# Weight staging in the projection phases: more staging rooms borrowed from working buffers, later weight waits on TensorE

A Trainium2 kernel in raw Bass, reviewed for correctness before it was run.

## The reference

~~~python
import numpy as np
import jax
import jax.numpy as jnp
def _softmax(x, axis=-1):
    return jax.nn.softmax(x, axis=axis)
def _gelu(x):
    return jax.nn.gelu(x, approximate=True)
def _silu(x):
    return jax.nn.silu(x)
def _sigmoid(x):
    return jax.nn.sigmoid(x)
def _layernorm(x, axis=-1, eps=1e-05):
    m = jnp.mean(x, axis=axis, keepdims=True)
    v = jnp.var(x, axis=axis, keepdims=True)
    return (x - m) / jnp.sqrt(v + eps)
def _scatter_add(tgt, idx, src, axis=0):
    return tgt.at[idx].add(src)
def _segment_sum(src, seg, n):
    return jax.ops.segment_sum(src, seg, n)
kernel_name = 'mk_xattn_seq_d2_seqx_r4_ddf4c1'
def setup_inputs(seed: int=0):
    np.random.seed(seed)
    _w = jnp.asarray
    def _rec_inputs():
        import jax
        import jax.numpy as jnp
        _rk = jax.random.key(seed)
        x = 7.22e-05 + 1 * jax.random.normal(jax.random.fold_in(_rk, 1), (4, 512, 256), jnp.float32)
        _lenS = 512 - jax.random.randint(jax.random.fold_in(_rk, 7), (4,), 0, max(1, 512 // 4) + 1, jnp.int32)
        _lenS2 = 1601 - jax.random.randint(jax.random.fold_in(_rk, 8), (4,), 0, max(1, 1601 // 4) + 1, jnp.int32)
        _ctx_768P = jax.random.normal(jax.random.fold_in(_rk, 11), (4, 16, 192), jnp.float32)
        _ctx_768c = jax.random.dirichlet(jax.random.fold_in(_rk, 511), 0.3 * jnp.ones((16,), jnp.float32), (4, 1601))
        _ctx_768t = jnp.einsum('bsk,bkd->bsd', _ctx_768c, _ctx_768P)
        _ctx_768t = _ctx_768t * jax.lax.rsqrt(jnp.mean(jnp.square(_ctx_768t)) + 1e-12) * 0.953939
        ctx_768 = 0.000651243 + 0.998673 * (_ctx_768t + 0.3 * jax.random.normal(jax.random.fold_in(_rk, 611), (4, 1601, 192), jnp.float32))
        return (x, ctx_768)
    x, ctx_768 = _rec_inputs()
    def _L0_xattn_setup():
        import jax, jax.numpy as jnp
        import numpy as np
        HEADS = 16
        D_HEAD = 64
        EPS = 1e-05
        def _ln(x, g, b):
            m = jnp.mean(x, axis=-1, keepdims=True)
            v = jnp.var(x, axis=-1, keepdims=True)
            return (x - m) * jax.lax.rsqrt(v + EPS) * g + b
        def _attn(xq, xc, Wq, Wk, Wv, Wo, bo):
            B, N, _ = xq.shape
            S = xc.shape[1]
            q = (xq @ Wq).reshape(B, N, HEADS, D_HEAD)
            k = (xc @ Wk).reshape(B, S, HEADS, D_HEAD)
            v = (xc @ Wv).reshape(B, S, HEADS, D_HEAD)
            scale = D_HEAD ** (-0.5)
            scores = jnp.einsum('bnhd,bshd->bhns', q, k) * scale
            attn = jax.nn.softmax(scores, axis=-1)
            out = jnp.einsum('bhns,bshd->bnhd', attn, v).reshape(B, N, HEADS * D_HEAD)
            return out @ Wo + bo
        def _geglu_ff(x, Wp, bp, Wf, bf):
            h = x @ Wp + bp
            a, gate = jnp.split(h, 2, axis=-1)
            return a * jax.nn.gelu(gate, approximate=False) @ Wf + bf
        key = jax.random.key(seed)
        ks = jax.random.split(key, 16)
        dim, ctx, inner, ffin = (256, 192, HEADS * D_HEAD, 4 * 256)
        def w(k, i, o):
            return jax.random.normal(k, (i, o), jnp.float32) * i ** (-0.5)
        inp = {'x': jax.random.normal(ks[0], (4, 512, dim), jnp.float32), 'context': jax.random.normal(ks[1], (4, 77, ctx), jnp.float32), 'Wq1': w(ks[2], dim, inner), 'Wk1': w(ks[3], dim, inner), 'Wv1': w(ks[4], dim, inner), 'Wo1': w(ks[5], inner, dim), 'bo1': jnp.zeros((dim,), jnp.float32), 'Wq2': w(ks[6], dim, inner), 'Wk2': w(ks[7], ctx, inner), 'Wv2': w(ks[8], ctx, inner), 'Wo2': w(ks[9], inner, dim), 'bo2': jnp.zeros((dim,), jnp.float32), 'Wp': w(ks[10], dim, 2 * ffin), 'bp': jnp.zeros((2 * ffin,), jnp.float32), 'Wf': w(ks[11], ffin, dim), 'bf': jnp.zeros((dim,), jnp.float32), 'g1': jnp.ones((dim,), jnp.float32), 'b1': jnp.zeros((dim,), jnp.float32), 'g2': jnp.ones((dim,), jnp.float32), 'b2': jnp.zeros((dim,), jnp.float32), 'g3': jnp.ones((dim,), jnp.float32), 'b3': jnp.zeros((dim,), jnp.float32)}
        return inp
    _L0_xattn_all = _L0_xattn_setup()
    _L0_xattn_in = {k: v for k, v in _L0_xattn_all.items() if k in ('Wq1', 'Wk1', 'Wv1', 'Wo1', 'bo1', 'Wq2', 'Wk2', 'Wv2', 'Wo2', 'bo2', 'Wp', 'bp', 'Wf', 'bf', 'g1', 'b1', 'g2', 'b2', 'g3', 'b3')}
    del _L0_xattn_all
    def _L1_xattn_setup():
        import jax, jax.numpy as jnp
        import numpy as np
        EPS = 1e-05
        def _ln(x, g, b):
            m = jnp.mean(x, axis=-1, keepdims=True)
            v = jnp.var(x, axis=-1, keepdims=True)
            return (x - m) * jax.lax.rsqrt(v + EPS) * g + b
        def _attn(x, ctx, wq, wk, wv, wo, bo, num_heads):
            B, T, _ = x.shape
            S = ctx.shape[1]
            E = wq.shape[1]
            hd = E // num_heads
            q = (x @ wq).reshape(B, T, num_heads, hd)
            k = (ctx @ wk).reshape(B, S, num_heads, hd)
            v = (ctx @ wv).reshape(B, S, num_heads, hd)
            scores = jnp.einsum('bthd,bshd->bhts', q, k) / np.sqrt(hd).astype(x.dtype)
            p = jax.nn.softmax(scores, axis=-1)
            o = jnp.einsum('bhts,bshd->bthd', p, v).reshape(B, T, E)
            return o @ wo + bo
        def _ffn(x, w1, b1, w2, b2):
            h = jax.nn.gelu(x @ w1 + b1, approximate=False)
            return h @ w2 + b2
        key = jax.random.key(seed)
        H, CD, FF = (256, 192, 1024)
        ks = jax.random.split(key, 20)
        s = 0.02
        inp = {'x': jax.random.normal(ks[0], (4, 256, H), jnp.float32), 'context': jax.random.normal(ks[1], (4, 77, CD), jnp.float32), 'sq_w': jax.random.normal(ks[2], (H, H), jnp.float32) * s, 'sk_w': jax.random.normal(ks[3], (H, H), jnp.float32) * s, 'sv_w': jax.random.normal(ks[4], (H, H), jnp.float32) * s, 'so_w': jax.random.normal(ks[5], (H, H), jnp.float32) * s, 'so_b': jnp.zeros((H,), jnp.float32), 'cq_w': jax.random.normal(ks[6], (H, H), jnp.float32) * s, 'ck_w': jax.random.normal(ks[7], (CD, H), jnp.float32) * s, 'cv_w': jax.random.normal(ks[8], (CD, H), jnp.float32) * s, 'co_w': jax.random.normal(ks[9], (H, H), jnp.float32) * s, 'co_b': jnp.zeros((H,), jnp.float32), 'n1_g': jnp.ones((H,), jnp.float32), 'n1_b': jnp.zeros((H,), jnp.float32), 'n2_g': jnp.ones((H,), jnp.float32), 'n2_b': jnp.zeros((H,), jnp.float32), 'n3_g': jnp.ones((H,), jnp.float32), 'n3_b': jnp.zeros((H,), jnp.float32), 'n4_g': jnp.ones((H,), jnp.float32), 'n4_b': jnp.zeros((H,), jnp.float32), 'f1_w1': jax.random.normal(ks[10], (H, FF), jnp.float32) * s, 'f1_b1': jnp.zeros((FF,), jnp.float32), 'f1_w2': jax.random.normal(ks[11], (FF, H), jnp.float32) * s, 'f1_b2': jnp.zeros((H,), jnp.float32), 'f2_w1': jax.random.normal(ks[12], (H, FF), jnp.float32) * s, 'f2_b1': jnp.zeros((FF,), jnp.float32), 'f2_w2': jax.random.normal(ks[13], (FF, H), jnp.float32) * s, 'f2_b2': jnp.zeros((H,), jnp.float32)}
        return inp
    _L1_xattn_all = _L1_xattn_setup()
    _L1_xattn_in = {k: v for k, v in _L1_xattn_all.items() if k in ('sq_w', 'sk_w', 'sv_w', 'so_w', 'so_b', 'cq_w', 'ck_w', 'cv_w', 'co_w', 'co_b', 'n1_g', 'n1_b', 'n2_g', 'n2_b', 'n3_g', 'n3_b', 'n4_g', 'n4_b', 'f1_w1', 'f1_b1', 'f1_w2', 'f1_b2', 'f2_w1', 'f2_b1', 'f2_w2', 'f2_b2')}
    del _L1_xattn_all
    return {'x': x, 'ctx_768': ctx_768, 'L0_xattn_Wq1': _L0_xattn_in['Wq1'], 'L0_xattn_Wk1': _L0_xattn_in['Wk1'], 'L0_xattn_Wv1': _L0_xattn_in['Wv1'], 'L0_xattn_Wo1': _L0_xattn_in['Wo1'], 'L0_xattn_bo1': _L0_xattn_in['bo1'], 'L0_xattn_Wq2': _L0_xattn_in['Wq2'], 'L0_xattn_Wk2': _L0_xattn_in['Wk2'], 'L0_xattn_Wv2': _L0_xattn_in['Wv2'], 'L0_xattn_Wo2': _L0_xattn_in['Wo2'], 'L0_xattn_bo2': _L0_xattn_in['bo2'], 'L0_xattn_Wp': _L0_xattn_in['Wp'], 'L0_xattn_bp': _L0_xattn_in['bp'], 'L0_xattn_Wf': _L0_xattn_in['Wf'], 'L0_xattn_bf': _L0_xattn_in['bf'], 'L0_xattn_g1': _L0_xattn_in['g1'], 'L0_xattn_b1': _L0_xattn_in['b1'], 'L0_xattn_g2': _L0_xattn_in['g2'], 'L0_xattn_b2': _L0_xattn_in['b2'], 'L0_xattn_g3': _L0_xattn_in['g3'], 'L0_xattn_b3': _L0_xattn_in['b3'], 'L1_xattn_sq_w': _L1_xattn_in['sq_w'], 'L1_xattn_sk_w': _L1_xattn_in['sk_w'], 'L1_xattn_sv_w': _L1_xattn_in['sv_w'], 'L1_xattn_so_w': _L1_xattn_in['so_w'], 'L1_xattn_so_b': _L1_xattn_in['so_b'], 'L1_xattn_cq_w': _L1_xattn_in['cq_w'], 'L1_xattn_ck_w': _L1_xattn_in['ck_w'], 'L1_xattn_cv_w': _L1_xattn_in['cv_w'], 'L1_xattn_co_w': _L1_xattn_in['co_w'], 'L1_xattn_co_b': _L1_xattn_in['co_b'], 'L1_xattn_n1_g': _L1_xattn_in['n1_g'], 'L1_xattn_n1_b': _L1_xattn_in['n1_b'], 'L1_xattn_n2_g': _L1_xattn_in['n2_g'], 'L1_xattn_n2_b': _L1_xattn_in['n2_b'], 'L1_xattn_n3_g': _L1_xattn_in['n3_g'], 'L1_xattn_n3_b': _L1_xattn_in['n3_b'], 'L1_xattn_n4_g': _L1_xattn_in['n4_g'], 'L1_xattn_n4_b': _L1_xattn_in['n4_b'], 'L1_xattn_f1_w1': _L1_xattn_in['f1_w1'], 'L1_xattn_f1_b1': _L1_xattn_in['f1_b1'], 'L1_xattn_f1_w2': _L1_xattn_in['f1_w2'], 'L1_xattn_f1_b2': _L1_xattn_in['f1_b2'], 'L1_xattn_f2_w1': _L1_xattn_in['f2_w1'], 'L1_xattn_f2_b1': _L1_xattn_in['f2_b1'], 'L1_xattn_f2_w2': _L1_xattn_in['f2_w2'], 'L1_xattn_f2_b2': _L1_xattn_in['f2_b2']}
def reference(x, ctx_768, L0_xattn_Wq1, L0_xattn_Wk1, L0_xattn_Wv1, L0_xattn_Wo1, L0_xattn_bo1, L0_xattn_Wq2, L0_xattn_Wk2, L0_xattn_Wv2, L0_xattn_Wo2, L0_xattn_bo2, L0_xattn_Wp, L0_xattn_bp, L0_xattn_Wf, L0_xattn_bf, L0_xattn_g1, L0_xattn_b1, L0_xattn_g2, L0_xattn_b2, L0_xattn_g3, L0_xattn_b3, L1_xattn_sq_w, L1_xattn_sk_w, L1_xattn_sv_w, L1_xattn_so_w, L1_xattn_so_b, L1_xattn_cq_w, L1_xattn_ck_w, L1_xattn_cv_w, L1_xattn_co_w, L1_xattn_co_b, L1_xattn_n1_g, L1_xattn_n1_b, L1_xattn_n2_g, L1_xattn_n2_b, L1_xattn_n3_g, L1_xattn_n3_b, L1_xattn_n4_g, L1_xattn_n4_b, L1_xattn_f1_w1, L1_xattn_f1_b1, L1_xattn_f1_w2, L1_xattn_f1_b2, L1_xattn_f2_w1, L1_xattn_f2_b1, L1_xattn_f2_w2, L1_xattn_f2_b2):
    import jax
    import jax.numpy as jnp
    def _L0_xattn_ref(x, context, Wq1, Wk1, Wv1, Wo1, bo1, Wq2, Wk2, Wv2, Wo2, bo2, Wp, bp, Wf, bf, g1, b1, g2, b2, g3, b3):
        import jax, jax.numpy as jnp
        import numpy as np
        HEADS = 16
        D_HEAD = 64
        EPS = 1e-05
        def _ln(x, g, b):
            m = jnp.mean(x, axis=-1, keepdims=True)
            v = jnp.var(x, axis=-1, keepdims=True)
            return (x - m) * jax.lax.rsqrt(v + EPS) * g + b
        def _attn(xq, xc, Wq, Wk, Wv, Wo, bo):
            B, N, _ = xq.shape
            S = xc.shape[1]
            q = (xq @ Wq).reshape(B, N, HEADS, D_HEAD)
            k = (xc @ Wk).reshape(B, S, HEADS, D_HEAD)
            v = (xc @ Wv).reshape(B, S, HEADS, D_HEAD)
            scale = D_HEAD ** (-0.5)
            scores = jnp.einsum('bnhd,bshd->bhns', q, k) * scale
            attn = jax.nn.softmax(scores, axis=-1)
            out = jnp.einsum('bhns,bshd->bnhd', attn, v).reshape(B, N, HEADS * D_HEAD)
            return out @ Wo + bo
        def _geglu_ff(x, Wp, bp, Wf, bf):
            h = x @ Wp + bp
            a, gate = jnp.split(h, 2, axis=-1)
            return a * jax.nn.gelu(gate, approximate=False) @ Wf + bf
        x = _attn(_ln(x, g1, b1), _ln(x, g1, b1), Wq1, Wk1, Wv1, Wo1, bo1) + x
        x = _attn(_ln(x, g2, b2), context, Wq2, Wk2, Wv2, Wo2, bo2) + x
        x = _geglu_ff(_ln(x, g3, b3), Wp, bp, Wf, bf) + x
        return x
    def _L1_xattn_ref(x, context, sq_w, sk_w, sv_w, so_w, so_b, cq_w, ck_w, cv_w, co_w, co_b, n1_g, n1_b, n2_g, n2_b, n3_g, n3_b, n4_g, n4_b, f1_w1, f1_b1, f1_w2, f1_b2, f2_w1, f2_b1, f2_w2, f2_b2):
        import jax, jax.numpy as jnp
        import numpy as np
        EPS = 1e-05
        def _ln(x, g, b):
            m = jnp.mean(x, axis=-1, keepdims=True)
            v = jnp.var(x, axis=-1, keepdims=True)
            return (x - m) * jax.lax.rsqrt(v + EPS) * g + b
        def _attn(x, ctx, wq, wk, wv, wo, bo, num_heads):
            B, T, _ = x.shape
            S = ctx.shape[1]
            E = wq.shape[1]
            hd = E // num_heads
            q = (x @ wq).reshape(B, T, num_heads, hd)
            k = (ctx @ wk).reshape(B, S, num_heads, hd)
            v = (ctx @ wv).reshape(B, S, num_heads, hd)
            scores = jnp.einsum('bthd,bshd->bhts', q, k) / np.sqrt(hd).astype(x.dtype)
            p = jax.nn.softmax(scores, axis=-1)
            o = jnp.einsum('bhts,bshd->bthd', p, v).reshape(B, T, E)
            return o @ wo + bo
        def _ffn(x, w1, b1, w2, b2):
            h = jax.nn.gelu(x @ w1 + b1, approximate=False)
            return h @ w2 + b2
        NUM_HEADS = 16
        x = _attn(_ln(x, n1_g, n1_b), _ln(x, n1_g, n1_b), sq_w, sk_w, sv_w, so_w, so_b, NUM_HEADS) + x
        x = _ffn(_ln(x, n2_g, n2_b), f1_w1, f1_b1, f1_w2, f1_b2) + x
        x = _attn(_ln(x, n3_g, n3_b), context, cq_w, ck_w, cv_w, co_w, co_b, NUM_HEADS) + x
        x = _ffn(_ln(x, n4_g, n4_b), f2_w1, f2_b1, f2_w2, f2_b2) + x
        return x
    x = _L0_xattn_ref(x, ctx_768, L0_xattn_Wq1, L0_xattn_Wk1, L0_xattn_Wv1, L0_xattn_Wo1, L0_xattn_bo1, L0_xattn_Wq2, L0_xattn_Wk2, L0_xattn_Wv2, L0_xattn_Wo2, L0_xattn_bo2, L0_xattn_Wp, L0_xattn_bp, L0_xattn_Wf, L0_xattn_bf, L0_xattn_g1, L0_xattn_b1, L0_xattn_g2, L0_xattn_b2, L0_xattn_g3, L0_xattn_b3)
    x = _L1_xattn_ref(x, ctx_768, L1_xattn_sq_w, L1_xattn_sk_w, L1_xattn_sv_w, L1_xattn_so_w, L1_xattn_so_b, L1_xattn_cq_w, L1_xattn_ck_w, L1_xattn_cv_w, L1_xattn_co_w, L1_xattn_co_b, L1_xattn_n1_g, L1_xattn_n1_b, L1_xattn_n2_g, L1_xattn_n2_b, L1_xattn_n3_g, L1_xattn_n3_b, L1_xattn_n4_g, L1_xattn_n4_b, L1_xattn_f1_w1, L1_xattn_f1_b1, L1_xattn_f1_w2, L1_xattn_f1_b2, L1_xattn_f2_w1, L1_xattn_f2_b1, L1_xattn_f2_w2, L1_xattn_f2_b2)
    return x
_drawn_inputs = setup_inputs
def setup_inputs(seed=0):
    import zlib
    import numpy as np
    out = dict(_drawn_inputs(seed))
    spreads = {'L0_xattn_bo1': (0.0, 0.1),
     'L0_xattn_bo2': (0.0, 0.1),
     'L0_xattn_bp': (0.0, 0.1),
     'L0_xattn_bf': (0.0, 0.1),
     'L0_xattn_g1': (1.0, 0.2),
     'L0_xattn_b1': (0.0, 0.1),
     'L0_xattn_g2': (1.0, 0.2),
     'L0_xattn_b2': (0.0, 0.408),
     'L0_xattn_g3': (1.0, 0.2),
     'L0_xattn_b3': (0.0, 0.1),
     'L1_xattn_so_b': (0.0, 0.1),
     'L1_xattn_co_b': (0.0, 0.1),
     'L1_xattn_n1_g': (1.0, 0.6),
     'L1_xattn_n1_b': (0.0, 0.8),
     'L1_xattn_n2_g': (1.0, 0.6),
     'L1_xattn_n2_b': (0.0, 0.8),
     'L1_xattn_n3_g': (1.0, 0.6),
     'L1_xattn_n3_b': (0.0, 0.8),
     'L1_xattn_n4_g': (1.0, 0.6),
     'L1_xattn_n4_b': (0.0, 0.8),
     'L1_xattn_f1_b1': (0.0, 0.322),
     'L1_xattn_f1_b2': (0.0, 0.1),
     'L1_xattn_f2_b1': (0.0, 0.323),
     'L1_xattn_f2_b2': (0.0, 0.1)}
    factors = {'L1_xattn_sq_w': 8.0, 'L1_xattn_sk_w': 8.0, 'L1_xattn_cq_w': 8.0, 'L1_xattn_ck_w': 8.0}
    for name, (base, spread) in spreads.items():
        noise = np.random.default_rng([zlib.crc32(name.encode()), seed]).standard_normal(out[name].shape)
        drawn = base * np.exp(spread * noise) if base else spread * noise
        out[name] = jnp.asarray(drawn.astype(out[name].dtype))
    for name, factor in factors.items():
        out[name] = (out[name] * factor).astype(out[name].dtype)
    return out
~~~

## The kernel before

This version passed the check below.

Parts that the change does not touch are left out, as marked.

~~~python
from contextlib import ExitStack
import concourse.bass as bass
from concourse import mybir
F32 = mybir.dt.float32
F32R = mybir.dt.float32r
ALU = mybir.AluOpType
ACT = mybir.ActivationFunctionType
AX = mybir.AxisListType
P = 128
B = 4
NQ = 512
DIM = 256
KT = DIM // P
CTX = 192
CP = CTX // 2
SC = 1601
SCP = SC + 1
HEADS = 16
FF = 1024
FT = FF // P
EPS = 1e-5
BANK = 512
class Attention:
# ... lines 24 to 40 left out
    def chunk_rows(self, c):
        return min(P, self.keys - c * P)
    def pair(self, cp):
        return [c for c in (2 * cp, 2 * cp + 1) if c < self.NC]
SELF0 = Attention("self0", 0, NQ, False)
CROSS0 = Attention("cross0", 0, SC, True)
SELF1 = Attention("self1", 1, NQ, False)
CROSS1 = Attention("cross1", 1, SC, True)
VECTORS = [("L0_xattn_bo1", 2), ("L0_xattn_bo2", 2), ("L0_xattn_bp", 16), ("L0_xattn_bf", 2),
# ... lines 50 to 58 left out
NVEC = _n
def words(ap):
    return ap.bitcast(F32) if ap.dtype == F32R else ap
class Program:
    def __init__(self, nc, ins, out, keep):
        self.nc, self.ins, self.out, self.keep = nc, ins, out, keep
        self.phase_sems, self.old_sems, self.handles, self.old_handles = ExitStack(), ExitStack(), [], []
        def dram(name, shape, dt):
            return nc.dram_tensor(name, shape, dt, kind="Internal").ap()
# ... lines 68 to 81 left out
    def sbuf(self, name, shape, dt):
        return self.keep.enter_context(self.nc.sbuf_tensor(name, shape, dt))
    def sem(self, name):
        handle = self.phase_sems.enter_context(self.nc.semaphore(name))
        self.handles.append(handle)
        return handle
    def start_phase(self):
        self.old_sems.close()
# ... lines 90 to 94 left out
    def vcol(self, name, t):
        at = VEC_AT[name] + t
        return self.vec[:, at:at + 1]
def setup_phase(pr):
    nc = pr.nc
    pr.start_phase()
    vec_loaded, const_step = pr.sem("vec_loaded"), pr.sem("const_step")
    ctx_loaded = [pr.sem(f"ctx_loaded{s}") for s in range(2)]
    hi_done, lo_done = pr.sem("ctx_hi_done"), pr.sem("ctx_lo_done")
    stored = [pr.sem(f"ctx_stored{s}") for s in range(2)]
    with ExitStack() as st:
        raw = st.enter_context(nc.sbuf_tensor("ctx_raw", [CP, 2, 2 * SCP], F32))
        hi = st.enter_context(nc.sbuf_tensor("ctx_hi_sb", [CP, 2, 2 * SCP], F32R))
        lo = st.enter_context(nc.sbuf_tensor("ctx_lo_sb", [CP, 2, 2 * SCP], F32R))
# ... lines 109 to 152 left out
                nc.vector.tensor_tensor(lo[:, b % 2, :], raw[:, b % 2, :], hi[:, b % 2, :].bitcast(F32),
                                        ALU.subtract).then_inc(lo_done, 1)
def project_phase(pr, name, after=None, ff=None, attn=None, x_in=None, x_out=None):
    nc = pr.nc
    pr.start_phase()
    n_ln = (ff is not None) + (attn is not None)
    geglu = ff is not None and ff[0] == "geglu"
    a = attn[0] if attn else None
    qt = a.inner // P if attn else 0
    kcols = ([(0, NQ)] if not a.cross else [(0, 402), (402, 400), (802, 400), (1202, 400)]) if attn else []
    vhalf = a.inner // min(a.inner, BANK) if attn else 0
    vw = a.inner // vhalf if attn else 0
    at, ND = {}, 0
    for part, n in (("after", KT * bool(after)), ("ln_ff", 2 * bool(ff)), ("ff_a", FT * geglu),
                    ("ff_out", KT * bool(ff)), ("ln_attn", 2 * bool(attn)), ("q", qt), ("k", qt * len(kcols))):
        at[part] = ND
        ND += n
    N_GATE = FT if ff else 0
    NA = N_GATE + (a.NC * vhalf if attn else 0)
    x_final = (at["ff_out"] if ff else at["after"]) + KT
    NSPLIT = qt * (1 + len(kcols))
    NV = a.NC if attn else 0
    LN_DVE, LN_ACT = 3, 3
    uses = [(NSPLIT - s + 3) // 4 for s in range(4)]
    v_uses = [(NV - s + 1) // 2 for s in range(2)]
    def sem(what):
        return pr.sem(f"{name}_{what}")
    w_raw = [sem(f"w_raw{s}") for s in range(2)]
    w_hi, w_split = sem("w_hi"), sem("w_split")
    x_loaded, o_loaded, c_loaded, x_stored = sem("x_loaded"), sem("o_loaded"), sem("c_loaded"), sem("x_stored")
    d_tile, d_read, a_tile, a_read = sem("d_tile"), sem("d_read"), sem("a_tile"), sem("a_read")
    ln_dve, ln_act, u_hi, u_lo, hi_done = sem("ln_dve"), sem("ln_act"), sem("u_hi"), sem("u_lo"), sem("hi_done")
    split_stored = [sem(f"split_stored{s}") for s in range(4)]
    pad_done = sem("pad_done")
    v_stored = [sem(f"v_stored{s}") for s in range(2)]
    with ExitStack() as st:
        def sb(what, shape, dt=F32):
            return st.enter_context(nc.sbuf_tensor(f"{name}_{what}", shape, dt))
        weights = []
        def weight(which, p, t, n):
            pair = [sb(f"{which}_{h}", [p, t, n], F32R) for h in ("hi", "lo")]
            weights.append((which, pair[0], pair[1], p, t, n))
            return pair
        if after:
            ko = after[0].groups_b
            wo = weight(after[1], P, ko, DIM)
        if ff:
            w1 = weight(ff[3], P, KT, FF * (1 + geglu))
            w2 = weight(ff[5], P, FT, DIM)
        if attn:
            kp_, ktl = (CP, 2) if a.cross else (P, KT)
            wq = weight(attn[3], P, KT, a.inner)
            wk = weight(attn[4], kp_, ktl, a.inner)
            wv = weight(attn[5], kp_, ktl, a.inner)
        x = sb("x", [P, KT, NQ])
        if n_ln:
            xc, sq, ud = sb("xc", [P, KT, NQ]), sb("sq", [P, KT, NQ]), sb("ud", [P, KT, NQ])
            var, dev = sb("var", [P, NQ]), sb("dev", [P, NQ])
            z = [sb(f"z_{h}", [P, KT, NQ], F32R) for h in ("hi", "lo")]
        if after:
            o = [sb(f"o_{h}", [P, ko, NQ], F32R) for h in ("hi", "lo")]
        if ff:
            u = [sb(f"u_{h}", [P, FT, NQ], F32R) for h in ("hi", "lo")]
            gate = sb("gate", [P, 2, NQ])
            uf = sb("uf", [P, 2, NQ]) if geglu else gate
        if attn:
            sp_hi, sp_lo = sb("split_hi", [P, 4, NQ], F32R), sb("split_lo", [P, 4, NQ], F32R)
            v_sb = sb("v_sb", [P, 2, a.groups_b * P])
            if a.cross:
                c = [sb(f"c_{h}", [CP, 2, SCP], F32R) for h in ("hi", "lo")]
        wtmp = sb("w_tmp", [P, 2, 1024])
        ps = st.enter_context(nc.psum_tensor(f"{name}_ps", [P, 8, BANK], F32))
        block = st.enter_context(nc.Block())
        pieces = []
        for which, hi, lo, p, t, n in weights:
            src = pr.ins[which].rearrange("(t p) n -> p t n", p=p)
            step = max(1, 1024 // n)
            for t0 in range(0, t, step):
                for n0 in range(0, n, 1024):
                    n1 = min(n, n0 + 1024)
                    t1 = min(t, t0 + step)
                    pieces.append((src[:, t0:t1, n0:n1], hi[:, t0:t1, n0:n1], lo[:, t0:t1, n0:n1],
                                   p, t1 - t0, n1 - n0))
        def raw_piece(i):
            _, _, _, p, t, n = pieces[i]
            return wtmp[0:p, i % 2, 0:t * n].rearrange("p (t n) -> p t n", t=t)
        def product3(pe, out, w, wsl, y, ysl, kts, first=True):
            n = 0
            for kt in range(kts):
                for wi, yi in ((0, 0), (0, 1), (1, 0)):
                    last = nc.tensor.matmul(out, w[wi][(slice(None), kt) + wsl], y[yi][(slice(None), kt) + ysl],
                                            start=(n == 0), stop=(n == 3 * kts - 1))
                    n += 1
            return last
        @block.sync
        def _(sp):
            def load_x(b):
                sp.dma_start(x[:], x_in[bass.ds(b, 1)].rearrange("b p t n -> (b p) t n")).then_inc(x_loaded, 16)
            def load_o(b):
                for h in range(2):
                    sp.dma_start(words(o[h][:]), pr.o[after[0].name][h][bass.ds(b * ko, ko)]
                                 .rearrange("g p n -> p g n")).then_inc(o_loaded, 16)
            def load_context(b):
                for h, src in enumerate((pr.ctx_hi, pr.ctx_lo)):
                    sp.dma_start(words(c[h][:]), src[bass.ds(b, 1)].rearrange("b p t s -> (b p) t s"))\
                        .then_inc(c_loaded, 16)
            def rows_of(scr, b, m, c0, w):
                flat = scr.rearrange("(b g) r s -> b (g r) s", b=B)
                return flat[bass.ds(b, 1), m * P:(m + 1) * P, c0:c0 + w].rearrange("b r s -> (b r) s")
            def store_split(b, n, scr, m, c0, w):
                sp.wait_ge(d_read, 1 + b * ND + at["q"] + n + 1)
                for part, src in zip(scr, (sp_hi, sp_lo)):
                    sp.dma_start(rows_of(part, b, m, c0, w), words(src[:, n % 4, 0:w]))\
                        .then_inc(split_stored[n % 4], 16)
            def element(b, more):
                sp.wait_ge(d_read, 1 + b * ND + (at["ln_attn"] + 1 if attn else x_final))
                if x_out is not None:
                    sp.dma_start(x_out[bass.ds(b, 1)].rearrange("b p t n -> (b p) t n"), x[:])\
                        .then_inc(x_stored, 16)
                if more:
                    if after:
                        load_o(b + 1)
                    if x_out is not None:
                        sp.wait_ge(x_stored, 16 * (b + 1))
                    load_x(b + 1)
                if attn:
                    for m in range(qt):
                        store_split(b, m, pr.q[a.name], m, 0, NQ)
                    for m in range(qt):
                        for n, (c0, w) in enumerate(kcols):
                            store_split(b, qt + m * len(kcols) + n, pr.k[a.name], m, c0, w)
                    for ch in range(NV):
                        sp.wait_ge(a_read, 1 + b * NA + N_GATE + (ch + 1) * vhalf)
                        r = a.chunk_rows(ch)
                        dst = pr.v[a.name][bass.ds(b * a.groups_b, a.groups_b), 0:r, ch, :]
                        sp.dma_start(dst.rearrange("g p m -> p g m"),
                                     v_sb[0:r, ch % 2, :].rearrange("p (g m) -> p g m", m=P))\
                            .then_inc(v_stored[ch % 2], 16)
                    if more and a.cross:
                        load_context(b + 1)
            for stored in split_stored + v_stored:
                sp.sem_inc(stored, 1)
            load_x(0)
            if after:
                load_o(0)
            if attn and a.cross:
                load_context(0)
            for i, piece in enumerate(pieces):
                if i >= 2:
                    sp.wait_ge(w_split, i - 1)
                sp.dma_start(raw_piece(i), piece[0]).then_inc(w_raw[i % 2], 16)
            with sp.Fori(0, B - 1, 1) as b:
                element(b, True)
            element(B - 1, False)
            if x_out is not None:
                sp.wait_ge(x_stored, 16 * B)
            if attn:
                for s in range(4):
                    if uses[s]:
                        sp.wait_ge(split_stored[s], 1 + 32 * B * uses[s])
                for s in range(2):
                    sp.wait_ge(v_stored[s], 1 + 16 * B * v_uses[s])
        @block.gpsimd
        def _(pool):
            pr.clear_old(pool)
            if attn and a.layer == 1:
                pad = v_sb[:].rearrange("p s (h m) -> p (s h) m", m=32)
                nc.gpsimd.memset(pad[:, :, 16:32], 0.0).then_inc(pad_done, 1)
                pool.wait_ge(pad_done, 1)
                nc.gpsimd.memset(pad[:, :, 16:17], 1.0).then_inc(pad_done, 1)
        @block.tensor
        def _(pe):
            pe.wait_ge(w_split, len(pieces))
            with pe.Fori(0, B, 1) as b:
                d = 0
                ac = 0
                def d_bank():
                    pe.wait_ge(d_read, 1 + b * ND + max(d - 3, 0))
                    return ps[:, d % 4, :]
                def a_bank():
                    pe.wait_ge(a_read, 1 + b * NA + max(ac - 3, 0))
                    return ps[:, 4 + ac % 4, :]
                ln = 0
                def mean_and_var():
                    nonlocal d, ln
                    base = (b * n_ln + ln) * LN_DVE
                    for what, src in ((0, x), (1, sq)):
                        if what:
                            pe.wait_ge(ln_act, (b * n_ln + ln) * LN_ACT + 1)
                        out = d_bank()
                        for kt in range(KT):
                            last = nc.tensor.matmul(out, pr.mean_ones[:], src[:, kt, :],
                                                    start=(kt == 0), stop=(kt == KT - 1))
                        last.then_inc(d_tile, 1)
                        d += 1
                    pe.wait_ge(ln_dve, base + LN_DVE)
                    ln += 1
                pe.wait_ge(x_loaded, 16 * (b + 1))
                if after:
                    pe.wait_ge(o_loaded, 32 * (b + 1))
                    for m in range(KT):
                        product3(pe, d_bank(), wo, (slice(m * P, (m + 1) * P),), o, (slice(None),), ko)\
                            .then_inc(d_tile, 1)
                        d += 1
                    pe.wait_ge(d_read, 1 + b * ND + d)
                if ff:
                    mean_and_var()
                    for m in range(FT):
                        g0 = FF * geglu + m * P
                        product3(pe, a_bank(), w1, (slice(g0, g0 + P),), z, (slice(None),), KT)\
                            .then_inc(a_tile, 1)
                        ac += 1
                        if geglu:
                            product3(pe, d_bank(), w1, (slice(m * P, (m + 1) * P),), z, (slice(None),), KT)\
                                .then_inc(d_tile, 1)
                            d += 1
                    pe.wait_ge(u_lo, 1 + (b + 1) * FT)
                    for m in range(KT):
                        product3(pe, d_bank(), w2, (slice(m * P, (m + 1) * P),), u, (slice(None),), FT)\
                            .then_inc(d_tile, 1)
                        d += 1
                    if attn:
                        pe.wait_ge(d_read, 1 + b * ND + d)
                if attn:
                    mean_and_var()
                    for m in range(qt):
                        product3(pe, d_bank(), wq, (slice(m * P, (m + 1) * P),), z, (slice(None),), KT)\
                            .then_inc(d_tile, 1)
                        d += 1
                    src, kts = (c, 2) if a.cross else (z, KT)
                    if a.cross:
                        pe.wait_ge(c_loaded, 32 * (b + 1))
                    for m in range(qt):
                        for c0, w in kcols:
                            product3(pe, d_bank()[:, 0:w], wk, (slice(m * P, (m + 1) * P),), src,
                                     (slice(c0, c0 + w),), kts).then_inc(d_tile, 1)
                            d += 1
                    for ch in range(NV):
                        r = a.chunk_rows(ch)
                        for hf in range(vhalf):
                            product3(pe, a_bank()[0:r, 0:vw], src, (slice(ch * P, ch * P + r),), wv,
                                     (slice(hf * vw, (hf + 1) * vw),), kts).then_inc(a_tile, 1)
                            ac += 1
                assert (d, ac) == (ND, NA)
        @block.scalar
        def _(act):
            for i in range(len(pieces)):
                act.wait_ge(w_raw[i % 2], 16 * (i // 2 + 1))
                nc.scalar.copy(pieces[i][1], raw_piece(i)).then_inc(w_hi, 1)
            act.sem_inc(a_read, 1)
            with act.Fori(0, B, 1) as b:
                d = ac = ln = 0
                def layernorm_act(gain):
                    nonlocal d, ln
                    act.wait_ge(d_read, 1 + b * ND + d + 1)
                    nc.scalar.activation(sq[:], xc[:], ACT.Square).then_inc(ln_act, 1)
                    act.wait_ge(ln_dve, (b * n_ln + ln) * LN_DVE + 1)
                    nc.scalar.activation(dev[:], var[:], ACT.Sqrt).then_inc(ln_act, 1)
                    act.wait_ge(ln_dve, (b * n_ln + ln) * LN_DVE + 2)
                    for kt in range(KT):
                        last = nc.scalar.activation(z[0][:, kt, :], ud[:, kt, :], ACT.Identity,
                                                    bias=pr.vcol(gain[1], kt))
                    last.then_inc(ln_act, 1)
                    d += 2
                    ln += 1
                if after:
                    d += KT
                if ff:
                    layernorm_act(ff[1:3])
                    bias = ff[4]
                    def u_round(m):
                        if geglu:
                            act.wait_ge(d_read, 1 + b * ND + at["ff_a"] + m + 1)
                        else:
                            act.wait_ge(a_read, 1 + b * NA + m + 1)
                        nc.scalar.copy(u[0][:, m, :], uf[:, m % 2, :]).then_inc(u_hi, 1)
                    for m in range(FT):
                        act.wait_ge(a_tile, b * NA + ac + 1)
                        if geglu:
                            act.wait_ge(d_read, 1 + b * ND + at["ff_a"] + max(m - 1, 0))
                        else:
                            act.wait_ge(u_lo, 1 + b * FT + max(m - 1, 0))
                        done = nc.scalar.activation(gate[:, m % 2, :], ps[:, 4 + ac % 4, :], ACT.Gelu,
                                                    bias=pr.vcol(bias, FT * geglu + m))
                        done.then_inc(a_read, 1)
                        ac += 1
                        if geglu:
                            d += 1
                        if m:
# ... lines 442 to 444 left out
                if attn:
                    layernorm_act(attn[1:3])
                    for m in range(NSPLIT):
                        w = NQ if m < qt else kcols[(m - qt) % len(kcols)][1]
                        act.wait_ge(d_tile, b * ND + d + 1)
                        act.wait_ge(split_stored[m % 4], 1 + 32 * (b * uses[m % 4] + m // 4))
# ... lines 451 to 468 left out
        def _(dve):
            for i in range(len(pieces)):
                dve.wait_ge(w_hi, i + 1)
                nc.vector.tensor_tensor(pieces[i][2], raw_piece(i), pieces[i][1].bitcast(F32), ALU.subtract)\
                    .then_inc(w_split, 1)
            dve.sem_inc(d_read, 1)
            dve.sem_inc(u_lo, 1)
            with dve.Fori(0, B, 1) as b:
                d = ln = 0
                def next_tile():
                    dve.wait_ge(d_tile, b * ND + d + 1)
                    return ps[:, d % 4, :]
                def layernorm_dve(gain):
                    nonlocal d, ln
                    dbase, abase = (b * n_ln + ln) * LN_DVE, (b * n_ln + ln) * LN_ACT
                    mean = next_tile()
                    for kt in range(KT):
                        last = nc.vector.tensor_tensor(xc[:, kt, :], x[:, kt, :], mean, ALU.subtract)
                    last.then_inc(d_read, 1)
                    d += 1
# ... lines 489 to 493 left out
                    for kt in range(KT):
                        last = nc.vector.scalar_tensor_tensor(
                            out=ud[:, kt, :], in0=xc[:, kt, :], scalar=pr.vcol(gain[0], kt), in1=dev[:],
                            op0=ALU.mult, op1=ALU.mult)
                    last.then_inc(ln_dve, 1)
                    dve.wait_ge(ln_act, abase + 3)
                    for kt in range(KT):
                        last = nc.vector.scalar_tensor_tensor(
                            out=z[1][:, kt, :], in0=ud[:, kt, :], scalar=pr.vcol(gain[1], kt),
                            in1=z[0][:, kt, :].bitcast(F32), op0=ALU.add, op1=ALU.subtract)
                    last.then_inc(ln_dve, 1)
# ... lines 505 to 513 left out
                dve.wait_ge(x_loaded, 16 * (b + 1))
                if after:
                    residual(after[2])
                if ff:
                    layernorm_dve(ff[1:3])
                    def u_low(m):
                        dve.wait_ge(u_hi, b * FT + m + 1)
                        nc.vector.tensor_tensor(u[1][:, m, :], uf[:, m % 2, :], u[0][:, m, :].bitcast(F32),
                                                ALU.subtract).then_inc(u_lo, 1)
                    for m in range(FT):
                        if geglu:
                            t = next_tile()
                            dve.wait_ge(a_read, 1 + b * NA + m + 1)
                            dve.wait_ge(u_lo, 1 + b * FT + max(m - 1, 0))
                            nc.vector.scalar_tensor_tensor(
                                out=uf[:, m % 2, :], in0=t, scalar=pr.vcol(ff[4], m), in1=gate[:, m % 2, :],
                                op0=ALU.add, op1=ALU.mult).then_inc(d_read, 1)
                            d += 1
                        if m:
                            u_low(m - 1)
                    u_low(FT - 1)
                    residual(ff[6])
                if attn:
                    layernorm_dve(attn[1:3])
                    for m in range(NSPLIT):
                        w = NQ if m < qt else kcols[(m - qt) % len(kcols)][1]
                        t = next_tile()
                        dve.wait_ge(hi_done, b * NSPLIT + m + 1)
# ... lines 542 to 545 left out
def attend_phase(pr, name, a):
    nc = pr.nc
    pr.start_phase()
    G, M, NC, NCP, U, NG, KP, NB, S = a.G, a.M, a.NC, a.NCP, a.U, a.NG, a.kp, a.NB, a.keys
    wide = a.layer == 0
    SLOTS = 3 if a.cross else 4
    RC = SLOTS
    IH = 4 * NB
    NI = IH * G
    NLOAD = (7 if wide else 9) + (NC * P > S)
    PIECE = P
    E = NC * G
    MXB, SCB = (3, 3) if a.cross else (4, 2)
    assert SLOTS * NI % MXB == 0 and SLOTS * E % SCB == 0
    def chunk_step(cp, h, k):
        return 2 * G * cp + len(a.pair(cp)) * h + k
    def items_until(u):
        return min(NI, -(-(u + 1) * NI // (U - 1)))
    row_at = [min(U - 1, next(u for u in range(U) if items_until(u) >= (h + 1) * IH) + 1) for h in range(G)]
    row_at[G - 1] = U
    def value_at(j):
        return j // 2 * G + G + 1 + j % 2 * (G // 2)
    RAW_AT = value_at(NC - 1) + 1
    MERGE_AT = U + (1 if NCP > 2 else 2)
    DEN_AT = U + 3 if wide else RAW_AT + 1
    DEN_COPY_AT = DEN_AT + 1
    if NCP > 2:
        RECIP_AT = [DEN_AT + 2 + (1 if wide else 2) * k for k in range(4)]
        DIVIDE_AT = RECIP_AT[3] + 1
    elif wide:
        RECIP_AT, DIVIDE_AT = [DEN_AT + 1, DEN_AT + 1, DEN_AT + 2, DEN_AT + 2], DEN_AT + 2
    else:
        RECIP_AT = [DEN_AT + 2 + k for k in range(4)]
        DIVIDE_AT = RECIP_AT[3]
    HIGH_AT = DIVIDE_AT + 1
    LOW_AT = HIGH_AT + 1
    PEEL = 2
    assert LOW_AT < (PEEL + 1) * U
    DEN_BACK, DEN_U = DEN_AT // U, DEN_AT % U
    early_rows = sum(p <= DEN_U for p in row_at)
    pool_sums = [(cp, h) for cp in range(1, min(NCP, 6)) for h in range(G)]
    dve_sums = [(cp, h) for cp in range(6, NCP) for h in range(G)] if wide else []
    def sem(what):
        return pr.sem(f"{name}_{what}")
    loaded = [sem(f"loaded{r}") for r in range(SLOTS)]
    zeros_set, first_zeros, ones_set = sem("zeros_set"), sem("first_zeros"), sem("ones_set")
    item_done, item_read, max_done = sem("item_done"), sem("item_read"), sem("max_done")
    row_done, row_copied = sem("row_done"), sem("row_copied")
    st_done, exp_done, pv_done, pv_copied = sem("st_done"), sem("exp_done"), sem("pv_done"), sem("pv_copied")
    pool_sum, dve_sum, merged = sem("pool_sum"), sem("dve_sum"), sem("merged")
    den_done, den_copied, inverted, divided = sem("den_done"), sem("den_copied"), sem("inverted"), sem("divided")
    o_hi_done, o_lo_done = sem("o_hi_done"), sem("o_lo_done")
    o_stored = [sem(f"o_stored{s}") for s in range(SLOTS)]
    with ExitStack() as st:
        def sb(what, shape, dt=F32):
            return st.enter_context(nc.sbuf_tensor(f"{name}_{what}", shape, dt))
        MR = 64 if wide else 96
        ROWS = 65 if wide else P
# ... lines 604 to 617 left out
        mx = st.enter_context(nc.psum_tensor(f"{name}_mx", [P, MXB, BANK], F32))
        sc = st.enter_context(nc.psum_tensor(f"{name}_sc", [P, SCB, BANK], F32))
        pv = st.enter_context(nc.psum_tensor(f"{name}_pv", [P, BANK], F32))
        aux = st.enter_context(nc.psum_tensor(f"{name}_aux", [P, BANK], F32))
        block = st.enter_context(nc.Block())
        def prob_of(c, cp, h):
            return prob[:, (c * NCP + cp) % RC, h]
        def groups(eng, body, end):
            for i in range(PEEL):
# ... lines 627 to 633 left out
        def late(u, at):
            return at // U if at % U == u else 0
        def exists(n, back):
            return n is None or n >= back
        def drain(steps):
            todo = [(g * U + at, g, step) for at, step in steps for g in range(NG - PEEL, NG)
# ... lines 640 to 643 left out
        def _(sp):
            def load(q, c):
# ... lines 646 to 657 left out
                if full < NC:
                    rows = a.chunk_rows(full)
                    moves.append((v[r][0:rows, full:NC, :], vs[0:rows, full:NC, :]))
                assert len(moves) == NLOAD
                for dst, src in moves:
                    sp.dma_start(words(dst), src).then_inc(loaded[r], 16)
# ... lines 664 to 683 left out
            for r in range(SLOTS):
                sp.wait_ge(o_stored[r], 1 + 32 * len(range(r, NG, SLOTS)))
        @block.gpsimd
        def _(pool):
# ... lines 688 to 695 left out
            def main(q, c, n):
                i = SLOTS * q + c
                for m, (cp, h) in enumerate(pool_sums):
                    pool.wait_ge(exp_done, i * E + chunk_step(cp, h + 1, 0))
                    if cp == 1:
# ... lines 701 to 703 left out
                    else:
                        pool.wait_ge(pool_sum, i * len(pool_sums) + m - G + 1)
                        other = prob_sum[:, h]
                    nc.gpsimd.tensor_tensor(prob_sum[:, h], prob_of(c, cp, h), other, ALU.add)\
# ... lines 708 to 711 left out
        def _(pe):
            def item(q, c, n, m):
# ... lines 714 to 717 left out
                h, t, at = m // IH, m % IH // NB, a.block_at[m % NB]
                if not (n == 0 and m < MXB):
                    pe.wait_ge(item_read, i * NI + m - MXB + 1)
                nc.tensor.matmul(mx[:, (c * NI + m) % MXB, 0:a.blk], qst[r][0:rows, h, t * P:(t + 1) * P],
                                 kst[r][0:rows, h, at:at + a.blk], start=True, stop=True)\
                    .then_inc(item_done, 1)
            def row(q, c, h, n, dens):
# ... lines 725 to 727 left out
                else:
                    pe.wait_ge(item_read, i * NI + (h + 1) * IH)
                if not (n == 0 and h == 0):
                    pe.wait_ge(row_copied, i * G + h)
                if not (isinstance(dens, int) and dens <= 0):
                    pe.wait_ge(den_copied, dens)
                for t in range(4):
                    last = nc.tensor.transpose(aux[0:1, t * P:(t + 1) * P], row_max[:, r, h, t], pr.ident[:])
                last.then_inc(row_done, 1)
            def scores(q, c, u, k, n):
                r, cp, h = c % SLOTS, u // G, u % G
                ch, e = 2 * cp + k, chunk_step(cp, h, k)
                rows, k0 = a.chunk_rows(ch), ch * P
                if not (n == 0 and e < SCB):
                    pe.wait_ge(exp_done, (SLOTS * q + c) * E + e - SCB + 1)
                out = sc[0:rows, (c * E + e) % SCB, :]
# ... lines 744 to 747 left out
            def values(q, c, j):
                r, i, cp = c % SLOTS, SLOTS * q + c, j // 2
                pe.wait_ge(exp_done, i * E + min(NC, 2 * cp + 2) * G)
                if j == 0 and not (isinstance(i, int) and i == 0):
                    pe.wait_ge(pv_copied, i)
                rows = a.chunk_rows(j)
# ... lines 754 to 758 left out
            def denominators(q, c, rows_before):
                r, i = c % SLOTS, SLOTS * q + c
                pe.wait_ge(row_copied, rows_before)
                if DEN_BACK > 1 or not isinstance(i, int) or i:
                    if not (isinstance(i, int) and i == 0):
                        pe.wait_ge(den_copied, i)
                if wide:
# ... lines 766 to 773 left out
            def main(q, c, n):
                i, ahead, done = SLOTS * q + c, n != NG - 1, 0
                for u in range(U):
# ... lines 777 to 781 left out
                    if u < G:
                        pe.wait_ge(row_copied, i * G + u + 1)
                    for k in range(len(a.pair(u // G))):
                        scores(q, c, u, k, n)
                        next_item()
# ... lines 787 to 792 left out
                    for j in range(NC):
                        back = value_at(j) // U
                        if value_at(j) % U == u and exists(n, back):
                            values(q, c - back, j)
                            next_item()
                    while todo:
                        next_item()
                    if DEN_U == u and exists(n, DEN_BACK):
                        denominators(q, c - DEN_BACK, (i + 1) * G + (early_rows if ahead else 0))
            if not wide:
# ... lines 803 to 812 left out
        def _(act):
# ... lines 814 to 818 left out
            def exps(q, c, u, known):
                i, cp, h = SLOTS * q + c, u // G, u % G
                back, cpb = -((cp - RC) // NCP), (cp - RC) % NCP
                if exists(known, back):
                    act.wait_ge(pv_done, (i - back) * NC + min(NC, 2 * cpb + 2))
                    if wide:
                        unit = (max(cpb, 1), h)
                        if unit in pool_sums:
                            act.wait_ge(pool_sum, (i - back) * len(pool_sums) + pool_sums.index(unit) + 1)
                        else:
                            act.wait_ge(dve_sum, (i - back) * len(dve_sums) + dve_sums.index(unit) + 1)
                for k, ch in enumerate(a.pair(cp)):
                    rows, e = a.chunk_rows(ch), chunk_step(cp, h, k)
                    act.wait_ge(st_done, i * E + e + 1)
# ... lines 833 to 842 left out
            def high_part(q, c):
                i = SLOTS * q + c
                act.wait_ge(divided, i + 1)
                if not (isinstance(i, int) and i < SLOTS):
                    act.wait_ge(o_stored[c % SLOTS], 1 + 32 * (q + c // SLOTS))
                nc.scalar.copy(o_hi[:, c % SLOTS, :], o_full[:, c % SLOTS, :]).then_inc(o_hi_done, 1)
            steps = [(RAW_AT, raw_copy), (DEN_COPY_AT, den_copy), (HIGH_AT, high_part)]
            def main(q, c, n):
                for u in range(U):
                    for at, step in steps:
                        if late(u, at) and exists(n, late(u, at)):
                            step(q, c - late(u, at))
                    exps(q, c, u, n)
# ... lines 856 to 866 left out
        def _(dve):
            def items(q, c, done, until):
                r, i = c % SLOTS, SLOTS * q + c
                for n in range(done, until):
                    h, t, nb = n // IH, n % IH // NB, n % NB
                    dve.wait_ge(item_done, i * NI + n + 1)
                    nc.vector.reduce_max(blk_max[:, r, h, t, nb:nb + 1], mx[:, (c * NI + n) % MXB, 0:a.blk], AX.X)\
                        .then_inc(item_read, 1)
                    if NB > 1 and n % IH == IH - 1:
                        dve.wait_ge(item_read, i * NI + n + 1)
                        nc.vector.reduce_max(row_max[:, r, h, :, 0], blk_max[:, r, h], AX.X)\
                            .then_inc(max_done, 1)
            def last_sums(q, c):
                i = SLOTS * q + c
                for n, (cp, h) in enumerate(dve_sums):
                    rows = a.chunk_rows(2 * cp)
                    dve.wait_ge(exp_done, i * E + chunk_step(cp, h + 1, 0))
                    dve.wait_ge(pool_sum, i * len(pool_sums) + len(pool_sums) - G + h + 1)
                    nc.vector.tensor_tensor(prob_sum[0:rows, h, 0, :], prob_sum[0:rows, h, 0, :],
                                            prob_of(c, cp, h)[0:rows, 0, :], ALU.add).then_inc(dve_sum, 1)
            def merge(q, c):
# ... lines 888 to 890 left out
                for h in range(G):
                    dve.wait_ge(pool_sum, i * len(pool_sums) + len(pool_sums) - G + h + 1)
                    if dve_sums:
                        dve.wait_ge(dve_sum, i * len(dve_sums) + h + 1)
                    nc.vector.tensor_tensor(chunk_sum[:, h, :], prob_sum[:, h, 0, :], prob_sum[:, h, 1, :],
                                            ALU.add).then_inc(merged, 1)
            def invert(q, c, k):
                dve.wait_ge(den_copied, SLOTS * q + c + 1)
                piece = den[:, c % SLOTS, k * PIECE:(k + 1) * PIECE]
                nc.vector.reciprocal(piece, piece).then_inc(inverted, 1)
            def divide(q, c):
                i = SLOTS * q + c
# ... lines 903 to 957 left out
_WEIGHTS = (["L0_xattn_" + w for w in ("Wq1", "Wk1", "Wv1", "Wo1", "Wq2", "Wk2", "Wv2", "Wo2", "Wp", "Wf")]
            + ["L1_xattn_" + w for w in ("sq_w", "sk_w", "sv_w", "so_w", "cq_w", "ck_w", "cv_w", "co_w",
                                         "f1_w1", "f1_w2", "f2_w1", "f2_w2")])
def kernel(**inputs):
# ... lines 962 to 982 left out
    ins = {n: nc.dram_tensor(n + "_in", t.shape, _mybir.dt.from_np(t.dtype), kind="ExternalInput").ap()
           for n, t in arrays.items()}
    out = nc.dram_tensor("out_x", (B, P, KT, NQ), F32, kind="ExternalOutput").ap()
# ... lines 986 to 990 left out
~~~

## The change

Each projection phase loads its weights in pieces, and each piece is split into a high and a low float32r part. The change stages these pieces through up to seven rooms instead of two, borrowing `xc`, `sq`, `ud`, `gate` and `uf`, which are idle until the main loop starts. More weight DMAs can then be in flight at once. TensorE no longer waits for every piece up front: it waits for each weight group just before first use, and the first load of `o` is queued behind the first pieces.

~~~diff
--- before.py
+++ after.py
@@ -176,9 +176,9 @@
     uses = [(NSPLIT - s + 3) // 4 for s in range(4)]
     v_uses = [(NV - s + 1) // 2 for s in range(2)]
     def sem(what):
         return pr.sem(f"{name}_{what}")
-    w_raw = [sem(f"w_raw{s}") for s in range(2)]
+    w_raw = [sem(f"w_raw{s}") for s in range(2 + 3 * bool(n_ln) + bool(ff) + geglu)]
     w_hi, w_split = sem("w_hi"), sem("w_split")
     x_loaded, o_loaded, c_loaded, x_stored = sem("x_loaded"), sem("o_loaded"), sem("c_loaded"), sem("x_stored")
     d_tile, d_read, a_tile, a_read = sem("d_tile"), sem("d_read"), sem("a_tile"), sem("a_read")
     ln_dve, ln_act, u_hi, u_lo, hi_done = sem("ln_dve"), sem("ln_act"), sem("u_hi"), sem("u_lo"), sem("hi_done")
@@ -222,9 +222,9 @@
                 c = [sb(f"c_{h}", [CP, 2, SCP], F32R) for h in ("hi", "lo")]
         wtmp = sb("w_tmp", [P, 2, 1024])
         ps = st.enter_context(nc.psum_tensor(f"{name}_ps", [P, 8, BANK], F32))
         block = st.enter_context(nc.Block())
-        pieces = []
+        pieces, split_by = [], {}
         for which, hi, lo, p, t, n in weights:
             src = pr.ins[which].rearrange("(t p) n -> p t n", p=p)
             step = max(1, 1024 // n)
             for t0 in range(0, t, step):
@@ -232,11 +232,16 @@
                     n1 = min(n, n0 + 1024)
                     t1 = min(t, t0 + step)
                     pieces.append((src[:, t0:t1, n0:n1], hi[:, t0:t1, n0:n1], lo[:, t0:t1, n0:n1],
                                    p, t1 - t0, n1 - n0))
+            split_by[which] = len(pieces)
+        rooms = [wtmp[:, 0, :], wtmp[:, 1, :]]
+        rooms += [t[:].rearrange("p k n -> p (k n)") for t in ([xc, sq, ud] if n_ln else []) + ([gate] if ff else [])
+                  + ([uf] if geglu else [])]
+        NR = len(rooms)
         def raw_piece(i):
             _, _, _, p, t, n = pieces[i]
-            return wtmp[0:p, i % 2, 0:t * n].rearrange("p (t n) -> p t n", t=t)
+            return rooms[i % NR][0:p, 0:t * n].rearrange("p (t n) -> p t n", t=t)
         def product3(pe, out, w, wsl, y, ysl, kts, first=True):
             n = 0
             for kt in range(kts):
                 for wi, yi in ((0, 0), (0, 1), (1, 0)):
@@ -292,16 +297,16 @@
                         load_context(b + 1)
             for stored in split_stored + v_stored:
                 sp.sem_inc(stored, 1)
             load_x(0)
-            if after:
-                load_o(0)
+            for i, piece in enumerate(pieces):
+                if i >= NR:
+                    sp.wait_ge(w_split, i - NR + 1)
+                sp.dma_start(raw_piece(i), piece[0]).then_inc(w_raw[i % NR], 16)
+                if after and i + 1 == min(NR, split_by[after[1]]):
+                    load_o(0)
             if attn and a.cross:
                 load_context(0)
-            for i, piece in enumerate(pieces):
-                if i >= 2:
-                    sp.wait_ge(w_split, i - 1)
-                sp.dma_start(raw_piece(i), piece[0]).then_inc(w_raw[i % 2], 16)
             with sp.Fori(0, B - 1, 1) as b:
                 element(b, True)
             element(B - 1, False)
             if x_out is not None:
@@ -321,9 +326,8 @@
                 pool.wait_ge(pad_done, 1)
                 nc.gpsimd.memset(pad[:, :, 16:17], 1.0).then_inc(pad_done, 1)
         @block.tensor
         def _(pe):
-            pe.wait_ge(w_split, len(pieces))
             with pe.Fori(0, B, 1) as b:
                 d = 0
                 ac = 0
                 def d_bank():
@@ -348,16 +352,18 @@
                     pe.wait_ge(ln_dve, base + LN_DVE)
                     ln += 1
                 pe.wait_ge(x_loaded, 16 * (b + 1))
                 if after:
+                    pe.wait_ge(w_split, split_by[after[1]])
                     pe.wait_ge(o_loaded, 32 * (b + 1))
                     for m in range(KT):
                         product3(pe, d_bank(), wo, (slice(m * P, (m + 1) * P),), o, (slice(None),), ko)\
                             .then_inc(d_tile, 1)
                         d += 1
                     pe.wait_ge(d_read, 1 + b * ND + d)
                 if ff:
                     mean_and_var()
+                    pe.wait_ge(w_split, split_by[ff[5]])
                     for m in range(FT):
                         g0 = FF * geglu + m * P
                         product3(pe, a_bank(), w1, (slice(g0, g0 + P),), z, (slice(None),), KT)\
                             .then_inc(a_tile, 1)
@@ -374,8 +380,9 @@
                     if attn:
                         pe.wait_ge(d_read, 1 + b * ND + d)
                 if attn:
                     mean_and_var()
+                    pe.wait_ge(w_split, len(pieces))
                     for m in range(qt):
                         product3(pe, d_bank(), wq, (slice(m * P, (m + 1) * P),), z, (slice(None),), KT)\
                             .then_inc(d_tile, 1)
                         d += 1
@@ -396,9 +403,9 @@
                 assert (d, ac) == (ND, NA)
         @block.scalar
         def _(act):
             for i in range(len(pieces)):
-                act.wait_ge(w_raw[i % 2], 16 * (i // 2 + 1))
+                act.wait_ge(w_raw[i % NR], 16 * (i // NR + 1))
                 nc.scalar.copy(pieces[i][1], raw_piece(i)).then_inc(w_hi, 1)
             act.sem_inc(a_read, 1)
             with act.Fori(0, B, 1) as b:
                 d = ac = ln = 0
~~~

## The check

The check is the build for the chip, then a run in the instruction-level simulator with its race detector on. The run must end, and the outputs must be finite and agree with the reference within bounds. The ways it can end:

A. it passes
B. a data race: two accesses to the same memory (SBUF, PSUM or DRAM) that nothing orders, a PSUM bank conflict among them
C. a semaphore race: a wait that different increments can meet, or an increment or clear that is not ordered with a wait and can change what the wait sees
D. deadlock or hang: instructions wait on each other for ever, whether the build finds the cycle, the simulator stops, or the run times out
E. NaN or inf turns up in an output or on the way
F. wrong values: finite, but they differ from the reference by more than the check allows
G. a read of memory that was never written or still holds another tile's data, or an access out of bounds
H. the build refuses the kernel: no space, an operand or instruction that the hardware rules do not allow, or a check of the builder such as low-precision accumulation
I. the chip stops the program with an error

## The review, before the run

**Borrowed rooms against main-loop writers (highest risk).** The rooms are written by SP DMAs. They are read by ScalarE's `copy` and VectorE's `subtract`, then overwritten in iteration 0.

- `sq`: ScalarE writes it after `act.wait_ge(d_read, 1 + b * ND + d + 1)`. VectorE raises that count only by an instruction behind all its splits, and each split waited for `w_hi`. Both engines' staging reads are covered.
- `ud`, `gate`, `uf`: their first writes sit further down the same LayerNorm chain (`ln_act`, `a_tile`, `a_read`). They are ordered.
- `xc`: VectorE writes it right after the mean tile, and that matmul now comes before the `w_split` wait.
  - With `after`, the residual raises `d_read` behind the splits. TensorE waits `d_read >= 1 + b * ND + d` before the mean, and VectorE waits for `d_tile`, so a semaphore chain closes.
  - A phase with LayerNorm but no `after` has a thinner chain. For layer-0 self-attention there are six pieces and NR = 5, so piece 2 sits in `xc`. Splits 3, 4 and 5 follow it on VectorE.
  - TensorE's first `d_bank()` waits `d_read >= 1`, met by `dve.sem_inc(d_read, 1)`, which stands after all splits. That is a sequencer increment, and the Trainium skill's PSUM page says such an increment on its own is not a completion signal.
  - What remains is a read followed by a write on one in-order VectorE queue, three instructions apart. ScalarE's read of that room is covered by `w_hi >= 6`. The old value cannot be lost physically. Only a detector that wants a semaphore for same-engine write-after-read and also ignores `sem_inc` would object.

**Room reuse among pieces.** SP waits `w_split >= i - NR + 1` before refilling room `i % NR`. That means the split of piece i − NR is done, and its copy before it. It is safe.

**Semaphore counts.** `w_raw` has 2 + 3·(n_ln>0) + ff + geglu members, the same terms as `rooms`. ScalarE waits `16 * (i // NR + 1)`, and only one DMA per semaphore is in flight. If there are fewer pieces than rooms (a last phase with 5 pieces and NR = 6), one semaphore stays unused, as `pad_done` already does elsewhere. At most five semaphores are added per phase.

**Weight waits on TensorE.** The append order is wo, w1, w2, wq, wk, wv, so `split_by[after[1]]`, `split_by[ff[5]]` and `len(pieces)` each cover what follows them. `w_split` rises in VectorE order after `w_hi`, so both halves are present. These constants are repeated in each trip on a monotone counter, so they are harmless.

**Deadlock.** SP's refills depend only on the ScalarE and VectorE prologues, and these depend on nothing from TensorE. `load_x(0)` is issued first. `load_o(0)` fires once, because `min(NR, split_by[...])` is between 1 and the number of pieces. `load_context(0)` follows the pieces and is needed only later. No cycle.

**Early reads on TensorE.** The mean matmul uses `mean_ones` from setup and `x`, guarded by `x_loaded`. The phase boundary orders the constants. `d_bank()` still holds it until the VectorE prologue has been issued, so the overlap gained is small.

**Shapes and space.** Each borrowed tensor is [128, 2, 512] F32, so 1024 words per partition. Pieces hold at most 1024: 1×1024, 4×256, or 2×n for smaller n. The flattened view is contiguous. The 96-partition context weights use `[0:p]` for both write and read. When not geglu, `uf` is `gate` and appears only once. No new SBUF is taken.

**Numerics.** The same split of the same data is made, and matmul order is unchanged. No new unwritten reads.

**Least trust:** the `xc` write in a phase without `after`.

A 0.76, B 0.14, C 0.03, D 0.02, E 0.01, F 0.01, G 0.01, H 0.02, I 0.00

Forecast: A.

## The result

The version failed with a data race.

~~~text
RaceCondition: Single-core race (core 0)
WRITE(p0_xc) without proper synchronization with prior op READ(p0_xc) which is DVE instruction #7, but this WRITE is only synchronized with DVE instructions through #5.
Prior Instruction I-821 : DVE TensorTensor wait:S[p0_w_hi]>=3 out=[dt.float32r@p0_L0_xattn_Wk1_lo_set:[[2048, 128], [1, 1024]]] in=[dt.float32@p0_xc_set:[[1024, 128], [1, 1024]], dt.float32@p0_L0_xattn_Wk1_hi_set:[[2048, 128], [1, 1024]]] op=AluOpType.subtract  update:S[p0_w_split]++1
Current Instruction I-845 : DVE TensorTensor wait:S[p0_d_tile]>=R[DVE_tmp_842] out=[dt.float32@p0_xc_set:[[1024, 128], [1, 512]]] in=[dt.float32@p0_x_set:[[1024, 128], [1, 512]], dt.float32@p0_ps_set:[[4096, 128], [1, 512]]] op=AluOpType.subtract 
~~~

## The repair

A later version passed the same check. Against the failing version:

~~~diff
--- before.py
+++ after.py
@@ -400,18 +400,19 @@
                             product3(pe, a_bank()[0:r, 0:vw], src, (slice(ch * P, ch * P + r),), wv,
                                      (slice(hf * vw, (hf + 1) * vw),), kts).then_inc(a_tile, 1)
                             ac += 1
                 assert (d, ac) == (ND, NA)
         @block.scalar
         def _(act):
             for i in range(len(pieces)):
                 act.wait_ge(w_raw[i % NR], 16 * (i // NR + 1))
                 nc.scalar.copy(pieces[i][1], raw_piece(i)).then_inc(w_hi, 1)
+            act.wait_ge(w_split, len(pieces))
             act.sem_inc(a_read, 1)
             with act.Fori(0, B, 1) as b:
                 d = ac = ln = 0
                 def layernorm_act(gain):
                     nonlocal d, ln
                     act.wait_ge(d_read, 1 + b * ND + d + 1)
                     nc.scalar.activation(sq[:], xc[:], ACT.Square).then_inc(ln_act, 1)
                     act.wait_ge(ln_dve, (b * n_ln + ln) * LN_DVE + 1)
                     nc.scalar.activation(dev[:], var[:], ACT.Sqrt).then_inc(ln_act, 1)
@@ -472,18 +473,19 @@
                                 src = src.rearrange("p (h m) -> p h m", m=16)
                             nc.scalar.copy(dst, src).then_inc(a_read, 1)
                             ac += 1
         @block.vector
         def _(dve):
             for i in range(len(pieces)):
                 dve.wait_ge(w_hi, i + 1)
                 nc.vector.tensor_tensor(pieces[i][2], raw_piece(i), pieces[i][1].bitcast(F32), ALU.subtract)\
                     .then_inc(w_split, 1)
+            dve.wait_ge(w_split, len(pieces))
             dve.sem_inc(d_read, 1)
             dve.sem_inc(u_lo, 1)
             with dve.Fori(0, B, 1) as b:
                 d = ln = 0
                 def next_tile():
                     dve.wait_ge(d_tile, b * ND + d + 1)
                     return ps[:, d % 4, :]
                 def layernorm_dve(gain):
                     nonlocal d, ln
~~~

## Which parts matter

Each of these was run through the same check:

- only the part of the repair at lines 409 to 409 (from `act.sem_inc(a_read, 1)`) of the failing version: failed with a data race, as before
- only the part of the repair at lines 481 to 481 (from `dve.sem_inc(d_read, 1)`) of the failing version: passed the check

## Why

The fault is a write-after-read on `xc` inside VectorE's own queue, with no semaphore between the two.

In the failing phase, `p0`, the pieces are two each of Wq1, Wk1 and Wv1, six in all. Each weight is 1024 wide, so `step` is 1 and each of the KT = 2 slices is one piece. `NR` is 5: two halves of `wtmp`, then `xc`, `sq`, `ud`. Piece 2 is the first slice of Wk1 and lands in `rooms[2]`, which is `xc`. The prior instruction in the message is that split: it waits `S[p0_w_hi]>=3`, writes Wk1_lo and reads 1024 words of `xc`.

The current instruction is the first half of `nc.vector.tensor_tensor(xc[:, kt, :], x[:, kt, :], mean, ALU.subtract)`. It waits only on `d_tile`. The chain behind that wait in trip 0 is:

- `mean_and_var()` takes its first bank after `pe.wait_ge(d_read, 1 + b * ND + max(d - 3, 0))`, which is a wait for 1.
- That 1 comes from `dve.sem_inc(d_read, 1)`. This bare increment stands after the splits but is not attached to any of them, so it does not say that they completed.
- The old `pe.wait_ge(w_split, len(pieces))` at the top of TensorE's block is gone. Its replacement in this phase stands after `mean_and_var()`, too late for this matmul.

So the chain brings in no split. VectorE does learn a little by another path. For piece 5 SP waits `w_split >= 5 - 5 + 1 = 1`, then loads. ScalarE copies the piece, and VectorE's last split waits `w_hi >= 6`. That orders later VectorE work behind split 0 only. If the splits are numbered consecutively, with piece 2 as #7, then split 0 is #5. This is exactly "only synchronized with DVE instructions through #5". The numbering is an inference, but it fits.

Later trips are ordered: in trip 0 TensorE passes its `w_split` wait before the q products, and VectorE waits for their `d_tile`.

The repair line that matters is `dve.wait_ge(w_split, len(pieces))` before `dve.sem_inc(d_read, 1)`. VectorE now waits for the completion of its own six splits, each attached to its instruction by `.then_inc(w_split, 1)`. Everything after it on VectorE, the `xc` write included, is ordered behind the read. The two bare increments of `d_read` and `u_lo` now also follow completed splits. This is a real completion wait, so it cures the missing order and does not merely hide it. Alone, it passed the check.

The ScalarE line, `act.wait_ge(w_split, len(pieces))` before `act.sem_inc(a_read, 1)`, has nothing to do with this race. Alone, it failed as before. The first mean matmul waits on `d_read`, not `a_read`, so delaying `a_read` adds no edge to the path. ScalarE's first write of `sq` already waits for a `d_read` raised by the `xc` subtract.

Two things are not settled. Only the first race was reported, so the runs do not show whether the failing version had others, for example in phases with `after`. Putting the TensorE wait back before `mean_and_var()` should also order the write; not run.

## On a chip

Probably only the checker objects: both accesses are on VectorE, three other splits lie between them, and the Trainium skill's page "VectorE: DVE Perf Modes" says the next operation does not start until the pipe empties, unless it is not held. That page measures stale read-after-write without a semaphore, removed by one intervening operation, but it measures no write-after-read, so harm is neither shown nor fully excluded.

## The review in hindsight

The review named the exact place, `xc` in a phase without `after`. It had the right rooms, the right three splits between the two accesses, and the right reason why `dve.sem_inc(d_read, 1)` is no completion signal. It still forecast A and gave B 0.14.

The step that went wrong is "The old value cannot be lost physically. Only a detector that wants a semaphore for same-engine write-after-read and also ignores `sem_inc` would object." This answered whether data would be lost. The check asks whether something orders the accesses. The second sentence held, for the detector was of that kind; what went wrong was to treat that as unlikely.

The visible code argued against that. GpSimd issues `pool.wait_ge(pad_done, 1)` between its own two memsets. VectorE issues `dve.wait_ge(item_read, i * NI + n + 1)` before reading its own maxima. Those are other kinds of dependency, but they show that in these places the kernel does not lean on queue order.

The review also stopped short of counting the one real edge. The refill of room 0 waits `w_split >= 1`, so VectorE is synchronised with split 0 and no further. That left split 2's read uncovered.

## What to carry to other kernels

When a scratch buffer is lent to a prologue, find the first main-loop write to it and trace a semaphore chain back to every prologue read, including reads on the same engine. In this check, queue order on VectorE did not count for a write after a read. A bare `sem_inc` after a run of instructions does not carry their completion; wait first on the semaphore those instructions raise. When a broad wait is moved later, list the orderings that it gave to others for free.
